# A change to a kernel

A Trainium2 kernel in Tile for eight cores. Each change is traced through the code before it is run; then its result is given, and at the end why.

## The inputs

From the reference program:

~~~python
kernel_name = 'mk_pixart_resid_d1_seqx_r4_3f8715'
~~~

The reference program's inputs, by name, type and shape, before any split over the cores:

~~~text
x: bfloat16 [16, 128, 256]
ctx_1024: bfloat16 [16, 128, 256]
condB_tau: bfloat16 [16]
fside_BxS2_0: bfloat16 [16, 128]
L0_xcond_Wq: bfloat16 [256, 256]
L0_xcond_bq: bfloat16 [256]
L0_xcond_Wk: bfloat16 [256, 256]
L0_xcond_bk: bfloat16 [256]
L0_xcond_Wv: bfloat16 [256, 256]
L0_xcond_bv: bfloat16 [256]
L0_xcond_Wo: bfloat16 [256, 256]
L0_xcond_bo: bfloat16 [256]
L0_ffn_W1: bfloat16 [8, 256, 1024]
L0_ffn_b1: bfloat16 [8, 1024]
L0_ffn_W2: bfloat16 [8, 1024, 256]
L0_ffn_b2: bfloat16 [8, 256]
L0_ffn_Wr: bfloat16 [256, 8]
L0_ffn_br: bfloat16 [8]
~~~

## The kernel

This version passes the check below.

~~~python
import concourse.bass as bass
from concourse import mybir
from concourse.masks import make_identity
BF = mybir.dt.bfloat16
F32 = mybir.dt.float32
AF = mybir.ActivationFunctionType
OP = mybir.AluOpType
AX = mybir.AxisListType
def input_shard_spec():
    c = ("core_a", "core_b", "hbm")
    return {
        "x": (c, None, None),
        "ctx_1024": (c, None, None),
        "condB_tau": (c,),
        "fside_BxS2_0": (c, None),
    }
def kernel(tc, ins, outs):
    nc = tc.nc
    out = outs[0]
    x_d, ctx_d = ins["x"], ins["ctx_1024"]
    with (
        tc.sbuf_pool(name="const", bufs=1) as cp,
        tc.sbuf_pool(name="work", bufs=2) as wp,
        tc.tile_pool(name="ps", bufs=8, space=bass.MemoryType.PSUM) as pp,
    ):
        def psum(shape, dt=F32):
            return pp.tile(shape, dt, name="ps", tag="ps")
        ctx = cp.tile([128, 2, 256], BF, name="ctx")
        x = cp.tile([128, 2, 256], BF, name="x")
        nc.sync.dma_start(out=ctx[:], in_=ctx_d[:, :, :].rearrange("b s d -> s b d"))
        nc.scalar.dma_start(out=x[:], in_=x_d[:, :, :].rearrange("b s d -> s b d"))
        W = {}
        for n, eng in (("k", nc.sync), ("q", nc.scalar), ("v", nc.sync), ("o", nc.scalar)):
            W[n] = cp.tile([128, 2, 256], BF, name="W" + n)
            eng.dma_start(out=W[n][:], in_=ins["L0_xcond_W" + n][:, :].rearrange("(t p) i -> p t i", p=128))
        tau = cp.tile([128, 2], BF, name="tau")
        nc.gpsimd.dma_start(out=tau[:], in_=ins["condB_tau"][:].unsqueeze(0).broadcast_to([128, 2]))
        ident = cp.tile([128, 128], BF, name="ident")
        make_identity(nc, ident[:])
        ones1 = cp.tile([1, 128], BF, name="ones1")
        nc.vector.memset(ones1[:], 1.0)
        aq_l = cp.tile([2, 16, 32], BF, name="aq_l")
        ak_l = cp.tile([2, 16, 32], BF, name="ak_l")
        aq_r = cp.tile([2, 2, 128], BF, name="aq_r")
        ak_r = cp.tile([2, 2, 128], BF, name="ak_r")
        for t in (aq_l, ak_l):
            nc.vector.memset(t[:], 0.0)
            nc.vector.memset(t[:, :, 16:17], 1.0)
            nc.vector.memset(t[0:1, :, 16:17], 0.0)
        nc.vector.memset(ak_l[0:1, :, 17:18], -1.0)
        nc.vector.memset(aq_r[:], 4.0)
        nc.vector.memset(ak_r[:], 4.0)
        nc.gpsimd.dma_start(out=aq_l[0:1, :, 0:16], in_=ins["L0_xcond_bq"][:].rearrange("(o h c) -> o h c", o=1, c=16))
        nc.gpsimd.dma_start(out=ak_l[0:1, :, 0:16], in_=ins["L0_xcond_bk"][:].rearrange("(o h c) -> o h c", o=1, c=16))
        nc.gpsimd.dma_start(out=ak_r[1:2], in_=ins["fside_BxS2_0"][:, :].unsqueeze(0))
        nc.vector.tensor_copy(aq_r[0:1], tau[0:1, :].unsqueeze(2).broadcast_to([1, 2, 128]))
        nc.vector.tensor_scalar(aq_r[:], aq_r[:], 0.25, None, OP.mult)
        nc.vector.tensor_scalar(ak_r[:], ak_r[:], 0.25, None, OP.mult)
        bv = cp.tile([1, 256], BF, name="bv")
        bo = cp.tile([1, 256], BF, name="bo")
        nc.gpsimd.dma_start(out=bv[:], in_=ins["L0_xcond_bv"][:].unsqueeze(0))
        nc.gpsimd.dma_start(out=bo[:], in_=ins["L0_xcond_bo"][:].unsqueeze(0))
        b1r = cp.tile([64, 128], BF, name="b1r")
        nc.gpsimd.dma_start(out=b1r[:], in_=ins["L0_ffn_b1"][:, :].rearrange("e (j p) -> (e j) p", p=128))
        b2 = cp.tile([8, 256], BF, name="b2")
        nc.gpsimd.dma_start(out=b2[:], in_=ins["L0_ffn_b2"][:, :])
        wr = cp.tile([128, 2, 8], BF, name="wr")
        nc.gpsimd.dma_start(out=wr[:], in_=ins["L0_ffn_Wr"][:, :].rearrange("(t p) e -> p t e", p=128))
        br = cp.tile([1, 8], BF, name="br")
        nc.gpsimd.dma_start(out=br[:], in_=ins["L0_ffn_br"][:].unsqueeze(0))
        w1, w2 = [], []
        for e in range(8):
            a = cp.tile([128, 2, 1024], BF, name=f"w1_{e}")
            nc.sync.dma_start(out=a[:], in_=ins["L0_ffn_W1"][e].rearrange("(k p) n -> p k n", p=128))
            w1.append(a)
            b = cp.tile([128, 8, 256], BF, name=f"w2_{e}")
            nc.sync.dma_start(out=b[:], in_=ins["L0_ffn_W2"][e].rearrange("(j p) d -> p j d", p=128))
            w2.append(b)
        mhalf = cp.tile([128, 2], F32, name="mhalf")
        nc.vector.memset(mhalf[:], -0.5)
        def stats(src, b, mv):
            st = wp.tile([128, 6], F32, name="st")
            nc.vector.bn_stats(st[:], src)
            nc.vector.bn_aggr(mv[:, b, :], st[:])
        def rstd_of(mv, rs):
            nc.vector.tensor_scalar(rs[:], mv[:, :, 1], 1e-5, None, OP.add)
            nc.gpsimd.tensor_tensor(rs[:], rs[:], mhalf[:], OP.pow)
        mv1 = cp.tile([128, 2, 2], F32, name="mv1")
        rs1 = cp.tile([128, 2], F32, name="rs1")
        for b in range(2):
            stats(x[:, b, :], b, mv1)
        rstd_of(mv1, rs1)
        rt1 = cp.tile([128, 2], F32, name="rt1")
        nc.vector.scalar_tensor_tensor(rt1[:], rs1[:], 0.25, tau[:], OP.mult, OP.mult)
        xs = cp.tile([128, 2, 256], BF, name="xs")
        for b in range(2):
            nc.vector.tensor_scalar(xs[:, b, :], x[:, b, :], mv1[:, b, 0:1], rt1[:, b : b + 1], OP.subtract, OP.mult)
        def transp(src, dst_fn, eng):
            ps = psum([128, 2, 256], BF)
            for kt in range(2):
                for t in range(2):
                    nc.tensor.transpose(ps[:, kt, t * 128 : (t + 1) * 128], src[:, t, kt * 128 : (kt + 1) * 128], ident[:])
            dst_fn(ps)
        wkT = cp.tile([128, 2, 16, 32], BF, name="wkT")
        wqT = cp.tile([128, 2, 16, 32], BF, name="wqT")
        nc.gpsimd.memset(wkT[:], 0.0)
        nc.gpsimd.memset(wqT[:], 0.0)
        wvT = cp.tile([128, 2, 256], BF, name="wvT")
        woT = cp.tile([128, 2, 256], BF, name="woT")
        ctxT = cp.tile([128, 2, 256], BF, name="ctxT")
        xsT = cp.tile([128, 2, 256], BF, name="xsT")
        def padcopy(dst, eng):
            def f(ps):
                for kt in range(2):
                    eng(out=dst[:, kt, :, 0:16], in_=ps[:, kt, :].rearrange("p (h c) -> p h c", c=16))
            return f
        vcopy = nc.vector.tensor_copy
        acopy = nc.scalar.copy
        transp(ctx, lambda ps: acopy(out=ctxT[:], in_=ps[:]), None)
        transp(W["k"], padcopy(wkT, acopy), None)
        transp(W["q"], padcopy(wqT, acopy), None)
        transp(xs, lambda ps: vcopy(out=xsT[:], in_=ps[:]), None)
        transp(W["v"], lambda ps: acopy(out=wvT[:], in_=ps[:]), None)
        transp(W["o"], lambda ps: acopy(out=woT[:], in_=ps[:]), None)
        qt = cp.tile([128, 4, 256], BF, name="qt")
        kt_ = cp.tile([128, 4, 256], BF, name="kt")
        for dst, wT, src, al, ar, cpy in ((kt_, wkT, ctxT, ak_l, ak_r, vcopy), (qt, wqT, xsT, aq_l, aq_r, acopy)):
            for o2 in range(2):
                ps = psum([128, 2, 256])
                for o in range(2):
                    ot = o2 * 2 + o
                    sl = slice(ot * 4, ot * 4 + 4)
                    nc.tensor.matmul(ps[:, o, :], lhsT=al[:, sl, :], rhs=ar[:], start=True, stop=False)
                    for k in range(2):
                        nc.tensor.matmul(ps[:, o, :], lhsT=wT[:, k, sl, :], rhs=src[:, k, :], start=False, stop=(k == 1))
                cpy(out=dst[:, o2 * 2 : o2 * 2 + 2, :], in_=ps[:])
        va = cp.tile([128, 2, 16, 17], BF, name="va")
        nc.gpsimd.memset(va[:, :, :, 16:17], 1.0)
        for b in range(2):
            ps = psum([128, 16, 16])
            nc.tensor.matmul(ps[:], lhsT=ones1[:], rhs=bv[:], start=True, stop=False)
            for k in range(2):
                nc.tensor.matmul(ps[:], lhsT=ctxT[:, k, b * 128 : b * 128 + 128], rhs=wvT[:, k, :], start=False, stop=(k == 1))
            vcopy(out=va[:, b, :, 0:16], in_=ps[:])
        x2 = cp.tile([128, 2, 256], F32, name="x2")
        msp = cp.tile([128, 2, 4, 4, 32], BF, name="msp")
        nc.gpsimd.memset(msp[:], 0.0)
        for b in range(2):
            tb = slice(b * 128, b * 128 + 128)
            pa = psum([128, 4, 128])
            nc.tensor.matmul(pa[:], lhsT=ident[:], rhs=qt[:, :, tb], start=True, stop=False, skip_group_check=True)
            for j in range(4):
                ps = psum([128, 4, 128])
                r = slice(32 * j, 32 * j + 32)
                for ot in range(4):
                    nc.tensor.matmul(ps[:, ot, :], lhsT=qt[r, ot, tb], rhs=kt_[r, ot, tb], start=True, stop=True)
                with nc.allow_low_precision(reason="row max in bf16"):
                    nc.vector.tensor_reduce(out=msp[:, b, :, j, 17], in_=ps[:], axis=AX.X, op=OP.max)
            for ot in range(4):
                nc.tensor.matmul(pa[:, ot, :], lhsT=msp[:, b, ot], rhs=ident[:], start=False, stop=True, skip_group_check=True)
            qa = wp.tile([128, 4, 128], BF, name="qa")
            acopy(out=qa[:], in_=pa[:])
            po = psum([128, 16, 17])
            for j in range(4):
                ps = psum([128, 4, 128])
                r = slice(32 * j, 32 * j + 32)
                for ot in range(4):
                    nc.tensor.matmul(ps[:, ot, :], lhsT=kt_[r, ot, tb], rhs=qa[r, ot, :], start=True, stop=True)
                pt = wp.tile([128, 4, 128], BF, name="pt", bufs=4)
                nc.scalar.activation(pt[:], ps[:], AF.Exp)
                for ot in range(4):
                    h = ot * 4 + j
                    nc.tensor.matmul(po[:, h, :], lhsT=pt[:, ot, :], rhs=va[:, b, h, :], start=True, stop=True)
            rec = wp.tile([128, 16], F32, name="rec")
            nc.vector.reciprocal(rec[:], po[:, :, 16])
            at = wp.tile([128, 16, 16], BF, name="at")
            nc.vector.tensor_tensor(at[:], po[:, :, 0:16], rec[:].unsqueeze(2).broadcast_to([128, 16, 16]), OP.mult)
            pt_ = psum([128, 2, 128], BF)
            for k in range(2):
                nc.tensor.transpose(pt_[:, k, :], at[:].rearrange("p h c -> p (h c)")[:, k * 128 : k * 128 + 128], ident[:])
            atT = wp.tile([128, 2, 128], BF, name="atT")
            vcopy(out=atT[:], in_=pt_[:])
            pr = psum([128, 256])
            nc.tensor.matmul(pr[:], lhsT=ones1[:], rhs=bo[:], start=True, stop=False)
            for k in range(2):
                nc.tensor.matmul(pr[:], lhsT=atT[:, k, :], rhs=woT[:, k, :], start=False, stop=(k == 1))
            nc.vector.tensor_tensor(x2[:, b, :], pr[:], x[:, b, :], OP.add)
        mv2 = cp.tile([128, 2, 2], F32, name="mv2")
        rs2 = cp.tile([128, 2], F32, name="rs2")
        for b in range(2):
            stats(x2[:, b, :], b, mv2)
        rstd_of(mv2, rs2)
        xl = cp.tile([128, 2, 256], BF, name="xl")
        for b in range(2):
            nc.vector.tensor_scalar(xl[:, b, :], x2[:, b, :], mv2[:, b, 0:1], rs2[:, b : b + 1], OP.subtract, OP.mult)
        xlT = cp.tile([128, 2, 256], BF, name="xlT")
        transp(xl, lambda ps: vcopy(out=xlT[:], in_=ps[:]), None)
        wgt = cp.tile([128, 2, 8], F32, name="wgt")
        wT = cp.tile([8, 256], BF, name="wT")
        wb = cp.tile([128, 2, 8], BF, name="wb")
        for b in range(2):
            pl = psum([128, 8])
            nc.tensor.matmul(pl[:], lhsT=ones1[:], rhs=br[:], start=True, stop=False)
            for k in range(2):
                nc.tensor.matmul(pl[:], lhsT=xlT[:, k, b * 128 : b * 128 + 128], rhs=wr[:, k, :], start=False, stop=(k == 1))
            mx = wp.tile([128, 8], F32, name="mx")
            nc.vector.max(mx[:], pl[:])
            nm = wp.tile([128, 1], F32, name="nm")
            nc.vector.tensor_scalar(nm[:], mx[:, 0:1], -1.0, None, OP.mult)
            ex = wp.tile([128, 8], F32, name="ex")
            nc.scalar.activation(ex[:], pl[:], AF.Exp, bias=nm[:])
            em = wp.tile([128, 8], F32, name="em")
            nc.vector.scalar_tensor_tensor(em[:], pl[:], mx[:, 1:2], ex[:], OP.is_ge, OP.mult)
            sm = wp.tile([128, 1], F32, name="sm")
            nc.vector.reduce_sum(sm[:], em[:], axis=AX.X)
            nc.vector.reciprocal(sm[:], sm[:])
            nc.vector.tensor_scalar(wgt[:, b, :], em[:], sm[:], None, OP.mult)
            vcopy(out=wb[:, b, :], in_=wgt[:, b, :])
        pw = psum([8, 256], BF)
        for b in range(2):
            nc.tensor.transpose(pw[:, b * 128 : b * 128 + 128], wb[:, b, :], ident[:])
        vcopy(out=wT[:], in_=pw[:])
        pb = psum([128, 64], BF)
        nc.tensor.transpose(pb[:], b1r[:], ident[0:64, 0:64])
        b1T = cp.tile([128, 64], F32, name="b1T")
        vcopy(out=b1T[:], in_=pb[:])
        acc = cp.tile([128, 2, 256], F32, name="acc")
        for b in range(2):
            pc = psum([128, 256])
            nc.tensor.matmul(pc[:], lhsT=wT[:, b * 128 : b * 128 + 128], rhs=b2[:], start=True, stop=True)
            nc.vector.tensor_tensor(acc[:, b, :], pc[:], x2[:, b, :], OP.add)
        ob = cp.tile([128, 2, 256], BF, name="ob")
        for e in range(8):
            h = wp.tile([128, 8, 256], BF, name="h")
            for j2 in range(4):
                ps = psum([128, 2, 256])
                for jj in range(2):
                    j = j2 * 2 + jj
                    for k in range(2):
                        nc.tensor.matmul(ps[:, jj, :], lhsT=w1[e][:, k, j * 128 : j * 128 + 128], rhs=xlT[:, k, :], start=(k == 0), stop=(k == 1))
                    nc.scalar.activation(h[:, j, :], ps[:, jj, :], AF.Gelu_apprx_tanh, bias=b1T[:, e * 8 + j : e * 8 + j + 1])
            for b in range(2):
                py = psum([128, 256])
                for j in range(8):
                    nc.tensor.matmul(py[:], lhsT=h[:, j, b * 128 : b * 128 + 128], rhs=w2[e][:, j, :], start=(j == 0), stop=(j == 7))
                dst = ob if e == 7 else acc
                nc.vector.scalar_tensor_tensor(dst[:, b, :], py[:], wgt[:, b, e : e + 1], acc[:, b, :], OP.mult, OP.add)
        every = cp.tile([128, 8, 512], BF, name="every")
        with tc.collective(replica_groups=[list(range(8))], shared_outs=[every[:]], sems=1) as cc:
            (recv,) = cc.sems
            inc = cc.remote_dma_broadcast_einops(every[:], ob[:].rearrange("p b d -> p (b d)"), remote_sem=recv, repeat="R p f -> S p R f")
            cc.wait_inc(recv, 16, acquire=[every[:]])
        nc.sync.dma_start(
            out=out[:, :, :].rearrange("(r b) s d -> s r b d", b=2),
            in_=every[:].rearrange("p r (b d) -> p r b d", b=2),
        )
~~~

## The check

Each version is built for the chip and then run in the instruction-level simulator with its race detector on. The run must end, and the outputs must be finite and agree with the reference within bounds. A version can fail by a data race, a semaphore race, a deadlock, NaN or inf, wrong values, a read of memory that it has not written, or a refusal by the build. The simulator fills memory that was never written with NaN and refuses most reads of bytes that still belong to an earlier tile. Tile gives a tile its slot at its first write; tiles of one tag take their slots in the order in which the code first writes them, while other ready work may be reordered; a deadlock over slots is found when the kernel is built.

## Change 1, to the kernel above

~~~diff
--- before.py
+++ after.py
@@ -3,9 +3,13 @@
 from concourse.masks import make_identity
 BF = mybir.dt.bfloat16
 F32 = mybir.dt.float32
+F16 = mybir.dt.float16
+I32 = mybir.dt.int32
+U32 = mybir.dt.uint32
 AF = mybir.ActivationFunctionType
 OP = mybir.AluOpType
 AX = mybir.AxisListType
+ET = mybir.EngineType
 def input_shard_spec():
     c = ("core_a", "core_b", "hbm")
     return {
@@ -16,241 +20,459 @@
     }
 def kernel(tc, ins, outs):
     nc = tc.nc
-    out = outs[0]
-    x_d, ctx_d = ins["x"], ins["ctx_1024"]
     with (
         tc.sbuf_pool(name="const", bufs=1) as cp,
         tc.sbuf_pool(name="work", bufs=2) as wp,
-        tc.tile_pool(name="ps", bufs=8, space=bass.MemoryType.PSUM) as pp,
+        tc.tile_pool(name="ps", bufs=1, space=bass.MemoryType.PSUM) as pp,
+        tc.manual_schedule(engines={ET.PE, ET.DVE, ET.Activation, ET.Pool, ET.SP}),
     ):
-        def psum(shape, dt=F32):
-            return pp.tile(shape, dt, name="ps", tag="ps")
-        ctx = cp.tile([128, 2, 256], BF, name="ctx")
-        x = cp.tile([128, 2, 256], BF, name="x")
-        nc.sync.dma_start(out=ctx[:], in_=ctx_d[:, :, :].rearrange("b s d -> s b d"))
-        nc.scalar.dma_start(out=x[:], in_=x_d[:, :, :].rearrange("b s d -> s b d"))
-        W = {}
-        for n, eng in (("k", nc.sync), ("q", nc.scalar), ("v", nc.sync), ("o", nc.scalar)):
-            W[n] = cp.tile([128, 2, 256], BF, name="W" + n)
-            eng.dma_start(out=W[n][:], in_=ins["L0_xcond_W" + n][:, :].rearrange("(t p) i -> p t i", p=128))
-        tau = cp.tile([128, 2], BF, name="tau")
-        nc.gpsimd.dma_start(out=tau[:], in_=ins["condB_tau"][:].unsqueeze(0).broadcast_to([128, 2]))
-        ident = cp.tile([128, 128], BF, name="ident")
-        make_identity(nc, ident[:])
-        ones1 = cp.tile([1, 128], BF, name="ones1")
-        nc.vector.memset(ones1[:], 1.0)
-        aq_l = cp.tile([2, 16, 32], BF, name="aq_l")
-        ak_l = cp.tile([2, 16, 32], BF, name="ak_l")
-        aq_r = cp.tile([2, 2, 128], BF, name="aq_r")
-        ak_r = cp.tile([2, 2, 128], BF, name="ak_r")
-        for t in (aq_l, ak_l):
-            nc.vector.memset(t[:], 0.0)
-            nc.vector.memset(t[:, :, 16:17], 1.0)
-            nc.vector.memset(t[0:1, :, 16:17], 0.0)
-        nc.vector.memset(ak_l[0:1, :, 17:18], -1.0)
-        nc.vector.memset(aq_r[:], 4.0)
-        nc.vector.memset(ak_r[:], 4.0)
-        nc.gpsimd.dma_start(out=aq_l[0:1, :, 0:16], in_=ins["L0_xcond_bq"][:].rearrange("(o h c) -> o h c", o=1, c=16))
-        nc.gpsimd.dma_start(out=ak_l[0:1, :, 0:16], in_=ins["L0_xcond_bk"][:].rearrange("(o h c) -> o h c", o=1, c=16))
-        nc.gpsimd.dma_start(out=ak_r[1:2], in_=ins["fside_BxS2_0"][:, :].unsqueeze(0))
-        nc.vector.tensor_copy(aq_r[0:1], tau[0:1, :].unsqueeze(2).broadcast_to([1, 2, 128]))
-        nc.vector.tensor_scalar(aq_r[:], aq_r[:], 0.25, None, OP.mult)
-        nc.vector.tensor_scalar(ak_r[:], ak_r[:], 0.25, None, OP.mult)
-        bv = cp.tile([1, 256], BF, name="bv")
-        bo = cp.tile([1, 256], BF, name="bo")
-        nc.gpsimd.dma_start(out=bv[:], in_=ins["L0_xcond_bv"][:].unsqueeze(0))
-        nc.gpsimd.dma_start(out=bo[:], in_=ins["L0_xcond_bo"][:].unsqueeze(0))
-        b1r = cp.tile([64, 128], BF, name="b1r")
-        nc.gpsimd.dma_start(out=b1r[:], in_=ins["L0_ffn_b1"][:, :].rearrange("e (j p) -> (e j) p", p=128))
-        b2 = cp.tile([8, 256], BF, name="b2")
-        nc.gpsimd.dma_start(out=b2[:], in_=ins["L0_ffn_b2"][:, :])
-        wr = cp.tile([128, 2, 8], BF, name="wr")
-        nc.gpsimd.dma_start(out=wr[:], in_=ins["L0_ffn_Wr"][:, :].rearrange("(t p) e -> p t e", p=128))
-        br = cp.tile([1, 8], BF, name="br")
-        nc.gpsimd.dma_start(out=br[:], in_=ins["L0_ffn_br"][:].unsqueeze(0))
-        w1, w2 = [], []
-        for e in range(8):
-            a = cp.tile([128, 2, 1024], BF, name=f"w1_{e}")
-            nc.sync.dma_start(out=a[:], in_=ins["L0_ffn_W1"][e].rearrange("(k p) n -> p k n", p=128))
-            w1.append(a)
-            b = cp.tile([128, 8, 256], BF, name=f"w2_{e}")
-            nc.sync.dma_start(out=b[:], in_=ins["L0_ffn_W2"][e].rearrange("(j p) d -> p j d", p=128))
-            w2.append(b)
-        mhalf = cp.tile([128, 2], F32, name="mhalf")
-        nc.vector.memset(mhalf[:], -0.5)
-        def stats(src, b, mv):
-            st = wp.tile([128, 6], F32, name="st")
-            nc.vector.bn_stats(st[:], src)
-            nc.vector.bn_aggr(mv[:, b, :], st[:])
-        def rstd_of(mv, rs):
-            nc.vector.tensor_scalar(rs[:], mv[:, :, 1], 1e-5, None, OP.add)
-            nc.gpsimd.tensor_tensor(rs[:], rs[:], mhalf[:], OP.pow)
-        mv1 = cp.tile([128, 2, 2], F32, name="mv1")
-        rs1 = cp.tile([128, 2], F32, name="rs1")
+        body(tc, nc, ins, outs[0], cp, wp, pp)
+def body(tc, nc, ins, out, cp, wp, pp):
+    nbuf = {"A": 2, "B": 4, "C": 2}
+    def psum(tag, shape, dt=F32):
+        return pp.tile(shape, dt, name="ps" + tag, tag=tag, bufs=nbuf[tag])
+    def sb(name, shape, dt=BF):
+        return cp.tile(shape, dt, name=name)
+    vcopy = nc.vector.tensor_copy
+    acopy = nc.scalar.copy
+    mm = nc.tensor.matmul
+    def zero(eng, ap):
+        eng.memset(ap.bitcast(U32), 0)
+    x, ctx = sb("x", [128, 2, 256]), sb("ctx", [128, 2, 256])
+    W = {n: sb("W" + n, [128, 2, 256]) for n in "qkvo"}
+    def loadw(eng, n):
+        eng.dma_start(out=W[n][:], in_=ins["L0_xcond_W" + n][:, :].rearrange("(t p) i -> p t i", p=128))
+    nc.sync.dma_start(out=x[:], in_=ins["x"][:, :, :].rearrange("b s d -> s b d"))
+    nc.scalar.dma_start(out=ctx[:], in_=ins["ctx_1024"][:, :, :].rearrange("b s d -> s b d"))
+    loadw(nc.sync, "k")
+    loadw(nc.scalar, "q")
+    loadw(nc.sync, "v")
+    loadw(nc.scalar, "o")
+    bvb = sb("bvb", [128, 256])
+    nc.sync.dma_start(out=bvb[:], in_=ins["L0_xcond_bv"][:].unsqueeze(0).broadcast_to([128, 256]))
+    nc.scalar.preload_act_table_set("natural_log_exp_and_others")
+    warm = sb("warm", [128, 512])
+    zero(nc.vector, warm[:])
+    ones = sb("ones", [128, 128])
+    nc.vector.memset(ones[:], 1.0)
+    aug = sb("aug", [128, 2, 16, 32])
+    augr = sb("augr", [128, 2, 2, 128])
+    zero(nc.vector, aug[:])
+    nc.vector.memset(aug[0:2, :, :, 16:17], 1.0)
+    nc.vector.memset(aug[0:1, :, :, 16:17], 0.0)
+    zero(nc.vector, augr[:])
+    nc.vector.memset(augr[0:2], 1.0)
+    bop = sb("bop", [128, 256])
+    zero(nc.vector, bop[:])
+    wkT = sb("wkT", [128, 2, 16, 32])
+    wqT = sb("wqT", [128, 2, 16, 32])
+    zero(nc.vector, wkT[:])
+    zero(nc.vector, wqT[:])
+    tau = sb("tau", [128, 2])
+    nc.gpsimd.dma_start(out=tau[:], in_=ins["condB_tau"][:].unsqueeze(0).broadcast_to([128, 2]))
+    ident = sb("ident", [128, 128])
+    nc.gpsimd.affine_select(out=ident[:], in_=ones[:], pattern=[[1, 128]], compare_op=OP.is_equal, fill=0.0, base=0, channel_multiplier=-1)
+    nc.gpsimd.dma_start(out=aug[0:1, 0, :, 0:16], in_=ins["L0_xcond_bq"][:].rearrange("(o h c) -> o h c", o=1, c=16))
+    nc.gpsimd.dma_start(out=aug[0:1, 1, :, 0:16], in_=ins["L0_xcond_bk"][:].rearrange("(o h c) -> o h c", o=1, c=16))
+    dl = sb("dl", [2, 2, 128])
+    nc.gpsimd.dma_start(out=dl[1:2], in_=ins["fside_BxS2_0"][:, :].unsqueeze(0))
+    nc.gpsimd.dma_start(out=bop[0:1, :], in_=ins["L0_xcond_bo"][:].unsqueeze(0))
+    wr = sb("wr", [128, 2, 8])
+    nc.gpsimd.dma_start(out=wr[:], in_=ins["L0_ffn_Wr"][:, :].rearrange("(t p) e -> p t e", p=128))
+    brb = sb("brb", [128, 8])
+    nc.gpsimd.dma_start(out=brb[:], in_=ins["L0_ffn_br"][:].unsqueeze(0).broadcast_to([128, 8]))
+    b1r = sb("b1r", [128, 128])
+    zero(nc.gpsimd, b1r[64:128])
+    nc.gpsimd.dma_start(out=b1r[0:64], in_=ins["L0_ffn_b1"][:, :].rearrange("e (j p) -> (e j) p", p=128))
+    b2 = sb("b2", [8, 256])
+    nc.gpsimd.dma_start(out=b2[:], in_=ins["L0_ffn_b2"][:, :])
+    w1, w2 = [], []
+    for e in range(8):
+        a = sb(f"w1_{e}", [128, 2, 1024])
+        nc.sync.dma_start(out=a[:], in_=ins["L0_ffn_W1"][e].rearrange("(k p) n -> p k n", p=128))
+        w1.append(a)
+        b = sb(f"w2_{e}", [128, 8, 256])
+        nc.sync.dma_start(out=b[:], in_=ins["L0_ffn_W2"][e].rearrange("(j p) d -> p j d", p=128))
+        w2.append(b)
+    pw_ = psum("C", [128, 512])
+    for i in range(6):
+        mm(pw_[:], lhsT=warm[:, 0:128], rhs=warm[:], start=True, stop=True)
+    mv1 = sb("mv1", [128, 2, 2], F32)
+    lv1 = sb("lv1", [128, 2], F32)
+    rs1 = sb("rs1", [128, 2], F32)
+    rt1 = sb("rt1", [128, 2], F32)
+    eps = sb("eps", [128, 1], F32)
+    nc.vector.memset(eps[:], 1e-5)
+    xs = sb("xs", [128, 2, 256])
+    for b in range(2):
+        st = wp.tile([128, 6], F32, name="st")
+        nc.vector.bn_stats(st[:], x[:, b, :])
+        nc.vector.bn_aggr(mv1[:, b, :], st[:])
+    nc.scalar.activation(lv1[:], mv1[:, :, 1], AF.Ln, bias=eps[:])
+    nc.scalar.activation(rs1[:], lv1[:], AF.Exp, scale=-0.5)
+    ctxT, xsT = sb("ctxT", [128, 2, 256]), sb("xsT", [128, 2, 256])
+    wvT, woT = sb("wvT", [128, 2, 256]), sb("woT", [128, 2, 256])
+    def transp(src, tag):
+        ps = psum(tag, [128, 2, 256], BF)
+        for kt in range(2):
+            for t in range(2):
+                nc.tensor.transpose(ps[:, kt, t * 128 : (t + 1) * 128], src[:, t, kt * 128 : (kt + 1) * 128], ident[:])
+        return ps
+    def pad(dst, ps, cpy):
+        for kt in range(2):
+            cpy(out=dst[:, kt, :, 0:16], in_=ps[:, kt, :].rearrange("p (h c) -> p h c", c=16))
+    p_ctx = transp(ctx, "A")
+    p_wk = transp(W["k"], "B")
+    p_wq = transp(W["q"], "B")
+    vcopy(out=ctxT[:], in_=p_ctx[:])
+    pad(wkT, p_wk, acopy)
+    nc.vector.scalar_tensor_tensor(rt1[:], rs1[:], 0.25, tau[:], OP.mult, OP.mult)
+    for b in range(2):
+        nc.vector.tensor_scalar(xs[:, b, :], x[:, b, :], mv1[:, b, 0:1], rt1[:, b : b + 1], OP.subtract, OP.mult)
+    pad(wqT, p_wq, acopy)
+    nc.vector.tensor_scalar(augr[0:2, 1], dl[:], 0.25, None, OP.mult)
+    nc.vector.memset(augr[0:1, 1], 1.0)
+    nc.vector.tensor_scalar(augr[0:1, 0], tau[0:1, :].unsqueeze(2).broadcast_to([1, 2, 128]), 0.25, None, OP.mult)
+    qt, kt_ = sb("qt", [128, 4, 256]), sb("kt", [128, 4, 256])
+    def proj(i, wT, src, dst, tags, cpys):
+        for o2 in range(2):
+            ps = psum(tags[o2], [128, 2, 256])
+            for o in range(2):
+                sl = slice((o2 * 2 + o) * 4, (o2 * 2 + o) * 4 + 4)
+                mm(ps[:, o, :], lhsT=aug[:, i, sl, :], rhs=augr[:, i], start=True, stop=False)
+                for k in range(2):
+                    mm(ps[:, o, :], lhsT=wT[:, k, sl, :], rhs=src[:, k, :], start=False, stop=(k == 1))
+            cpys[o2](out=dst[:, o2 * 2 : o2 * 2 + 2, :], in_=ps[:])
+    p_xs = transp(xs, "A")
+    vcopy(out=xsT[:], in_=p_xs[:])
+    proj(1, wkT, ctxT, kt_, "BB", (acopy, vcopy))
+    proj(0, wqT, xsT, qt, "BB", (vcopy, acopy))
+    groups = [(b, j) for b in range(2) for j in range(4)]
+    msp = sb("msp", [128, 2, 4, 4])
+    nones = sb("nones", [128, 128])
+    nc.vector.memset(nones[:], -1.0)
+    S, T, PO, PT = {}, {}, {}, {}
+    va = sb("va", [128, 2, 16, 17])
+    def score(g, tag, l, r, dct):
+        b, j = groups[g]
+        ps = psum(tag, [128, 4, 128])
+        rows = slice(32 * j, 32 * j + 32)
+        tb = slice(b * 128, b * 128 + 128)
+        for o in range(4):
+            mm(ps[:, o, :], lhsT=l[rows, o, tb], rhs=r[rows, o, tb], start=(o == 0), stop=(o == 3), skip_group_check=True)
+        dct[g] = ps
+    def scores(g):
+        score(g, "B", qt, kt_, S)
+    def scoresT(g):
+        score(g, "A", kt_, qt, T)
+    def rowmax(g):
+        b, j = groups[g]
+        with nc.allow_low_precision(reason="row max in bf16"):
+            nc.vector.tensor_reduce(out=msp[:, b, j, :], in_=S[g][:], axis=AX.X, op=OP.max)
+    def submax(g, eng):
+        b, j = groups[g]
+        dg = wp.tile([128, 4, 128], BF, name="dg", bufs=3)
+        eng.tensor_tensor(
+            dg[:], ident[:].unsqueeze(1).broadcast_to([128, 4, 128]),
+            msp[:, b, j, :].unsqueeze(2).broadcast_to([128, 4, 128]), OP.mult)
+        mm(T[g][:], lhsT=nones[:], rhs=dg[:], start=False, stop=True, skip_group_check=True)
+        pt = wp.tile([128, 4, 128], BF, name="pt", bufs=4)
+        nc.scalar.activation(pt[:], T[g][:], AF.Exp)
+        PT[g] = pt
+    def pv(g):
+        b, j = groups[g]
+        if j == 0:
+            PO[b] = psum("C", [128, 16, 17])
+        for o in range(4):
+            h = o * 4 + j
+            mm(PO[b][:, h, :], lhsT=PT[g][:, o, :], rhs=va[:, b, h, :], start=True, stop=True)
+    for g in range(4):
+        scores(g)
+    scoresT(0)
+    scoresT(1)
+    p_wv = transp(W["v"], "C")
+    p_wo = transp(W["o"], "C")
+    acopy(out=wvT[:], in_=p_wv[:])
+    for b in range(2):
+        nc.gpsimd.memset(va[:, b, :, 16:17], 1.0)
+    acopy(out=woT[:], in_=p_wo[:])
+    pvs = []
+    for b in range(2):
+        ps = psum("C", [128, 256])
+        for k in range(2):
+            mm(ps[:], lhsT=ctxT[:, k, b * 128 : b * 128 + 128], rhs=wvT[:, k, :], start=(k == 0), stop=(k == 1))
+        pvs.append(ps)
+    rowmax(0)
+    for b in range(2):
+        nc.vector.tensor_tensor(va[:, b, :, 0:16], pvs[b][:].rearrange("p (h c) -> p h c", c=16), bvb[:].rearrange("p (h c) -> p h c", c=16), OP.add)
+    for g in range(8):
+        if g + 1 < 8:
+            rowmax(g + 1)
+        submax(g, nc.vector if g == 7 else nc.gpsimd)
+        if g >= 1:
+            pv(g - 1)
+        if g + 2 < 8:
+            scoresT(g + 2)
+        if g + 4 < 8:
+            scores(g + 4)
+    pv(7)
+    tri = sb("tri", [128, 128])
+    nc.gpsimd.affine_select(out=tri[:], in_=ones[:], pattern=[[1, 128]], compare_op=OP.is_ge, fill=0.0, base=0, channel_multiplier=-1)
+    iota8 = sb("iota8", [128, 8], F32)
+    nc.gpsimd.iota(iota8[:], pattern=[[1, 8]], base=0, channel_multiplier=0, allow_small_or_imprecise_dtypes=True)
+    iota256 = sb("iota256", [128, 256])
+    nc.gpsimd.iota(iota256[:], pattern=[[1, 256]], base=1, channel_multiplier=0, allow_small_or_imprecise_dtypes=True)
+    iota512 = sb("iota512", [128, 512], F16)
+    nc.gpsimd.iota(iota512[:], pattern=[[1, 512]], base=1, channel_multiplier=0, allow_small_or_imprecise_dtypes=True)
+    row0 = sb("row0", [128, 128])
+    zero(nc.gpsimd, row0[:])
+    nc.gpsimd.memset(row0[0:1], 1.0)
+    o256 = sb("o256", [128, 128])
+    nc.gpsimd.memset(o256[:], 1.0 / 256.0)
+    pm = psum("B", [128, 2, 8])
+    for k in range(2):
+        mm(pm[:, 0, :], lhsT=o256[:], rhs=wr[:, k, :], start=(k == 0), stop=(k == 1))
+    wrc = sb("wrc", [128, 2, 8], F32)
+    pb = psum("B", [128, 2, 8], BF)
+    for k in range(2):
+        nc.tensor.transpose(pb[:, k, :], b2[:, k * 128 : k * 128 + 128], ident[0:8, 0:8])
+    b2T = sb("b2T", [128, 2, 8], F32)
+    x2 = sb("x2", [128, 2, 256], F32)
+    x2T = sb("x2T", [128, 2, 2, 128], F32)
+    mv2 = sb("mv2", [128, 2, 2], F32)
+    lv2 = sb("lv2", [128, 2], F32)
+    rs2 = sb("rs2", [128, 2], F32)
+    xl = sb("xl", [128, 2, 256])
+    lg = sb("lg", [128, 2, 8], F32)
+    mx = sb("mx", [128, 2, 8], F32)
+    ix = sb("ix", [128, 2, 8], U32)
+    AT, PR, PX = {}, {}, {}
+    def norm(b):
+        po = PO[b]
+        rec = wp.tile([128, 16], F32, name="rec")
+        nc.vector.reciprocal(rec[:], po[:, :, 16])
+        at = wp.tile([128, 256], BF, name="at")
+        nc.vector.tensor_tensor(at[:].rearrange("p (h c) -> p h c", c=16), po[:, :, 0:16], rec[:].unsqueeze(2).broadcast_to([128, 16, 16]), OP.mult)
+        pt_ = psum("B", [128, 2, 128], BF)
+        for k in range(2):
+            nc.tensor.transpose(pt_[:, k, :], at[:, k * 128 : k * 128 + 128], ident[:])
+        AT[b] = pt_
+    def outproj0(b):
+        pr = psum("A", [128, 256])
+        mm(pr[:], lhsT=row0[:], rhs=bop[:], start=True, stop=False)
+        mm(pr[:], lhsT=ident[:], rhs=x[:, b, :], start=False, stop=False)
+        PR[b] = pr
+    def outproj1(b):
+        atT = wp.tile([128, 2, 128], BF, name="atT")
+        vcopy(out=atT[:], in_=AT[b][:])
+        pr = PR[b]
+        for k in range(2):
+            mm(pr[:], lhsT=atT[:, k, :], rhs=woT[:, k, :], start=False, stop=(k == 1))
+        px = psum("B", [128, 2, 128])
+        for d in range(2):
+            ds_ = slice(d * 128, d * 128 + 128)
+            mm(px[:, d, :], lhsT=bop[:, ds_], rhs=row0[:], start=True, stop=False)
+            mm(px[:, d, :], lhsT=x[:, b, ds_], rhs=ident[:], start=False, stop=False)
+            for k in range(2):
+                mm(px[:, d, :], lhsT=woT[:, k, ds_], rhs=atT[:, k, :], start=False, stop=(k == 1))
+        PX[b] = px
+        acopy(out=x2T[:, b], in_=px[:])
+        pl = psum("B", [128, 8])
+        for k in range(2):
+            mm(pl[:], lhsT=x2T[:, b, k, :], rhs=wrc[:, k, :], start=(k == 0), stop=(k == 1))
+        st = wp.tile([128, 6], F32, name="st")
+        nc.vector.bn_stats(st[:], pr[:])
+        nc.vector.bn_aggr(mv2[:, b, :], st[:])
+        nc.scalar.activation(lv2[:, b : b + 1], mv2[:, b, 1:2], AF.Ln, bias=eps[:])
+        nc.scalar.activation(rs2[:, b : b + 1], lv2[:, b : b + 1], AF.Exp, scale=-0.5)
+        acopy(out=x2[:, b, :], in_=pr[:])
+        return pl
+    def logits(b, pl):
+        nc.vector.scalar_tensor_tensor(lg[:, b, :], pl[:], rs2[:, b : b + 1], brb[:], OP.mult, OP.add)
+        nc.vector.max(mx[:, b, :], lg[:, b, :])
+        nc.vector.max_index(ix[:, b, :], mx[:, b, :], lg[:, b, :])
+    def ln2(b):
+        nc.vector.tensor_scalar(xl[:, b, :], PR[b][:], mv2[:, b, 0:1], rs2[:, b : b + 1], OP.subtract, OP.mult)
+    outproj0(0)
+    norm(0)
+    outproj0(1)
+    nc.vector.tensor_tensor(wrc[:], wr[:], pm[:, 0:1, :].broadcast_to([128, 2, 8]), OP.subtract)
+    pl0 = outproj1(0)
+    norm(1)
+    pl1 = outproj1(1)
+    logits(0, pl0)
+    ln2(0)
+    vcopy(out=b2T[:], in_=pb[:])
+    logits(1, pl1)
+    ixf = sb("ixf", [128, 2, 2], F32)
+    vcopy(out=ixf[:], in_=ix[:, :, 0:2])
+    hot = sb("hot", [128, 2, 2, 2, 8])
+    io_b = iota8[:].unsqueeze(1).unsqueeze(1).broadcast_to([128, 2, 2, 8])
+    ix_b = ixf[:].unsqueeze(3).broadcast_to([128, 2, 2, 8])
+    nc.vector.tensor_tensor(hot[:, :, :, 0, :], io_b, ix_b, OP.is_equal)
+    nc.vector.tensor_tensor(hot[:, :, :, 1, :], io_b, ix_b, OP.is_gt)
+    hs = sb("hs", [128, 2, 2, 8])
+    nc.vector.tensor_tensor(hs[:], hot[:, :, 0], hot[:, :, 1], OP.add)
+    ln2(1)
+    dd = sb("dd", [128, 2], F32)
+    nc.vector.tensor_tensor(dd[:], mx[:, :, 1], mx[:, :, 0], OP.subtract)
+    ex = sb("ex", [128, 2], F32)
+    nc.scalar.activation(ex[:], dd[:], AF.Exp)
+    junk = sb("junk", [128, 1], F32)
+    nc.scalar.activation(junk[:], eps[:], AF.Gelu_apprx_tanh)
+    pc = psum("B", [128, 4, 16])
+    hs2 = hs[:].rearrange("p b g e -> p b (g e)")
+    mm(pc[:, 2, :], lhsT=ones[:], rhs=hs2[:, 0], start=True, stop=False)
+    mm(pc[:, 2, :], lhsT=ones[:], rhs=hs2[:, 1], start=False, stop=True)
+    mm(pc[:, 0, :], lhsT=tri[:], rhs=hs2[:, 0], start=True, stop=True)
+    mm(pc[:, 1, :], lhsT=tri[:], rhs=hs2[:, 1], start=True, stop=False)
+    mm(pc[:, 1, :], lhsT=ones[:], rhs=hs2[:, 0], start=False, stop=True)
+    ci = sb("ci", [1, 16], I32)
+    nc.vector.tensor_scalar(ci[:, 0:8], pc[0:1, 2, 0:8], 1.0, None, OP.max)
+    vcopy(out=ci[:, 8:16], in_=pc[0:1, 2, 8:16])
+    posm = sb("posm", [128, 2, 8], F32)
+    nc.vector.tensor_tensor(posm[:], pc[:, 0:2, 0:8], hs[:, :, 0, :], OP.mult)
+    offs = sb("offs", [128, 8], F32)
+    vcopy(out=offs[:], in_=pc[:, 2, 8:16])
+    why = "counts and prefix sums of 256 tokens' two experts each"
+    _, cnt = nc.values_load_multi_w_load_instructions(
+        ci[0:1, 0:8], engines=[ET.PE, ET.Activation, ET.DVE], min_val=1, max_val=256, skip_runtime_bounds_check_because=why)
+    _, off = nc.values_load_multi_w_load_instructions(
+        ci[0:1, 8:16], engines=[ET.DVE], min_val=0, max_val=512, skip_runtime_bounds_check_because=why)
+    t1 = [nc.tensor.shape_register(3 * e) for e in range(8)]
+    tb_ = [nc.tensor.shape_register(3 * e + 1) for e in range(8)]
+    t2 = [nc.tensor.shape_register(3 * e + 2) for e in range(8)]
+    a2 = [nc.scalar.shape_register(e) for e in range(8)]
+    v1 = [nc.vector.shape_register(2 * e) for e in range(8)]
+    v2 = [nc.vector.shape_register(2 * e + 1) for e in range(8)]
+    def const_regs(eng, vals):
+        r = {}
+        for v in vals:
+            r[v] = eng.alloc_register(f"c{v}")
+            eng.reg_mov(r[v], v)
+        return r
+    cT = const_regs(nc.tensor, (1, 2, 256))
+    cA = const_regs(nc.scalar, (1, 2, 256))
+    cV = const_regs(nc.vector, (1, 2, 256))
+    def s1(c, n):
+        return [(c[1], n), (c[1], c[1]), (c[1], c[1]), (c[1], c[1])]
+    def s2(c, n):
+        return [(c[1], n), (c[256], c[2]), (c[1], c[1]), (c[1], c[1])]
+    def sbc(c, n):
+        return [(0, n), (c[1], c[2]), (c[1], c[1]), (c[1], c[1])]
+    pgm = sb("pgm", [128, 8, 2, 256])
+    def onehot(e, eng):
         for b in range(2):
-            stats(x[:, b, :], b, mv1)
-        rstd_of(mv1, rs1)
-        rt1 = cp.tile([128, 2], F32, name="rt1")
-        nc.vector.scalar_tensor_tensor(rt1[:], rs1[:], 0.25, tau[:], OP.mult, OP.mult)
-        xs = cp.tile([128, 2, 256], BF, name="xs")
-        for b in range(2):
-            nc.vector.tensor_scalar(xs[:, b, :], x[:, b, :], mv1[:, b, 0:1], rt1[:, b : b + 1], OP.subtract, OP.mult)
-        def transp(src, dst_fn, eng):
-            ps = psum([128, 2, 256], BF)
-            for kt in range(2):
-                for t in range(2):
-                    nc.tensor.transpose(ps[:, kt, t * 128 : (t + 1) * 128], src[:, t, kt * 128 : (kt + 1) * 128], ident[:])
-            dst_fn(ps)
-        wkT = cp.tile([128, 2, 16, 32], BF, name="wkT")
-        wqT = cp.tile([128, 2, 16, 32], BF, name="wqT")
-        nc.gpsimd.memset(wkT[:], 0.0)
-        nc.gpsimd.memset(wqT[:], 0.0)
-        wvT = cp.tile([128, 2, 256], BF, name="wvT")
-        woT = cp.tile([128, 2, 256], BF, name="woT")
-        ctxT = cp.tile([128, 2, 256], BF, name="ctxT")
-        xsT = cp.tile([128, 2, 256], BF, name="xsT")
-        def padcopy(dst, eng):
-            def f(ps):
-                for kt in range(2):
-                    eng(out=dst[:, kt, :, 0:16], in_=ps[:, kt, :].rearrange("p (h c) -> p h c", c=16))
-            return f
-        vcopy = nc.vector.tensor_copy
-        acopy = nc.scalar.copy
-        transp(ctx, lambda ps: acopy(out=ctxT[:], in_=ps[:]), None)
-        transp(W["k"], padcopy(wkT, acopy), None)
-        transp(W["q"], padcopy(wqT, acopy), None)
-        transp(xs, lambda ps: vcopy(out=xsT[:], in_=ps[:]), None)
-        transp(W["v"], lambda ps: acopy(out=wvT[:], in_=ps[:]), None)
-        transp(W["o"], lambda ps: acopy(out=woT[:], in_=ps[:]), None)
-        qt = cp.tile([128, 4, 256], BF, name="qt")
-        kt_ = cp.tile([128, 4, 256], BF, name="kt")
-        for dst, wT, src, al, ar, cpy in ((kt_, wkT, ctxT, ak_l, ak_r, vcopy), (qt, wqT, xsT, aq_l, aq_r, acopy)):
-            for o2 in range(2):
-                ps = psum([128, 2, 256])
-                for o in range(2):
-                    ot = o2 * 2 + o
-                    sl = slice(ot * 4, ot * 4 + 4)
-                    nc.tensor.matmul(ps[:, o, :], lhsT=al[:, sl, :], rhs=ar[:], start=True, stop=False)
-                    for k in range(2):
-                        nc.tensor.matmul(ps[:, o, :], lhsT=wT[:, k, sl, :], rhs=src[:, k, :], start=False, stop=(k == 1))
-                cpy(out=dst[:, o2 * 2 : o2 * 2 + 2, :], in_=ps[:])
-        va = cp.tile([128, 2, 16, 17], BF, name="va")
-        nc.gpsimd.memset(va[:, :, :, 16:17], 1.0)
-        for b in range(2):
-            ps = psum([128, 16, 16])
-            nc.tensor.matmul(ps[:], lhsT=ones1[:], rhs=bv[:], start=True, stop=False)
-            for k in range(2):
-                nc.tensor.matmul(ps[:], lhsT=ctxT[:, k, b * 128 : b * 128 + 128], rhs=wvT[:, k, :], start=False, stop=(k == 1))
-            vcopy(out=va[:, b, :, 0:16], in_=ps[:])
-        x2 = cp.tile([128, 2, 256], F32, name="x2")
-        msp = cp.tile([128, 2, 4, 4, 32], BF, name="msp")
-        nc.gpsimd.memset(msp[:], 0.0)
-        for b in range(2):
-            tb = slice(b * 128, b * 128 + 128)
-            pa = psum([128, 4, 128])
-            nc.tensor.matmul(pa[:], lhsT=ident[:], rhs=qt[:, :, tb], start=True, stop=False, skip_group_check=True)
-            for j in range(4):
-                ps = psum([128, 4, 128])
-                r = slice(32 * j, 32 * j + 32)
-                for ot in range(4):
-                    nc.tensor.matmul(ps[:, ot, :], lhsT=qt[r, ot, tb], rhs=kt_[r, ot, tb], start=True, stop=True)
-                with nc.allow_low_precision(reason="row max in bf16"):
-                    nc.vector.tensor_reduce(out=msp[:, b, :, j, 17], in_=ps[:], axis=AX.X, op=OP.max)
-            for ot in range(4):
-                nc.tensor.matmul(pa[:, ot, :], lhsT=msp[:, b, ot], rhs=ident[:], start=False, stop=True, skip_group_check=True)
-            qa = wp.tile([128, 4, 128], BF, name="qa")
-            acopy(out=qa[:], in_=pa[:])
-            po = psum([128, 16, 17])
-            for j in range(4):
-                ps = psum([128, 4, 128])
-                r = slice(32 * j, 32 * j + 32)
-                for ot in range(4):
-                    nc.tensor.matmul(ps[:, ot, :], lhsT=kt_[r, ot, tb], rhs=qa[r, ot, :], start=True, stop=True)
-                pt = wp.tile([128, 4, 128], BF, name="pt", bufs=4)
-                nc.scalar.activation(pt[:], ps[:], AF.Exp)
-                for ot in range(4):
-                    h = ot * 4 + j
-                    nc.tensor.matmul(po[:, h, :], lhsT=pt[:, ot, :], rhs=va[:, b, h, :], start=True, stop=True)
-            rec = wp.tile([128, 16], F32, name="rec")
-            nc.vector.reciprocal(rec[:], po[:, :, 16])
-            at = wp.tile([128, 16, 16], BF, name="at")
-            nc.vector.tensor_tensor(at[:], po[:, :, 0:16], rec[:].unsqueeze(2).broadcast_to([128, 16, 16]), OP.mult)
-            pt_ = psum([128, 2, 128], BF)
-            for k in range(2):
-                nc.tensor.transpose(pt_[:, k, :], at[:].rearrange("p h c -> p (h c)")[:, k * 128 : k * 128 + 128], ident[:])
-            atT = wp.tile([128, 2, 128], BF, name="atT")
-            vcopy(out=atT[:], in_=pt_[:])
-            pr = psum([128, 256])
-            nc.tensor.matmul(pr[:], lhsT=ones1[:], rhs=bo[:], start=True, stop=False)
-            for k in range(2):
-                nc.tensor.matmul(pr[:], lhsT=atT[:, k, :], rhs=woT[:, k, :], start=False, stop=(k == 1))
-            nc.vector.tensor_tensor(x2[:, b, :], pr[:], x[:, b, :], OP.add)
-        mv2 = cp.tile([128, 2, 2], F32, name="mv2")
-        rs2 = cp.tile([128, 2], F32, name="rs2")
-        for b in range(2):
-            stats(x2[:, b, :], b, mv2)
-        rstd_of(mv2, rs2)
-        xl = cp.tile([128, 2, 256], BF, name="xl")
-        for b in range(2):
-            nc.vector.tensor_scalar(xl[:, b, :], x2[:, b, :], mv2[:, b, 0:1], rs2[:, b : b + 1], OP.subtract, OP.mult)
-        xlT = cp.tile([128, 2, 256], BF, name="xlT")
-        transp(xl, lambda ps: vcopy(out=xlT[:], in_=ps[:]), None)
-        wgt = cp.tile([128, 2, 8], F32, name="wgt")
-        wT = cp.tile([8, 256], BF, name="wT")
-        wb = cp.tile([128, 2, 8], BF, name="wb")
-        for b in range(2):
-            pl = psum([128, 8])
-            nc.tensor.matmul(pl[:], lhsT=ones1[:], rhs=br[:], start=True, stop=False)
-            for k in range(2):
-                nc.tensor.matmul(pl[:], lhsT=xlT[:, k, b * 128 : b * 128 + 128], rhs=wr[:, k, :], start=False, stop=(k == 1))
-            mx = wp.tile([128, 8], F32, name="mx")
-            nc.vector.max(mx[:], pl[:])
-            nm = wp.tile([128, 1], F32, name="nm")
-            nc.vector.tensor_scalar(nm[:], mx[:, 0:1], -1.0, None, OP.mult)
-            ex = wp.tile([128, 8], F32, name="ex")
-            nc.scalar.activation(ex[:], pl[:], AF.Exp, bias=nm[:])
-            em = wp.tile([128, 8], F32, name="em")
-            nc.vector.scalar_tensor_tensor(em[:], pl[:], mx[:, 1:2], ex[:], OP.is_ge, OP.mult)
-            sm = wp.tile([128, 1], F32, name="sm")
-            nc.vector.reduce_sum(sm[:], em[:], axis=AX.X)
-            nc.vector.reciprocal(sm[:], sm[:])
-            nc.vector.tensor_scalar(wgt[:, b, :], em[:], sm[:], None, OP.mult)
-            vcopy(out=wb[:, b, :], in_=wgt[:, b, :])
-        pw = psum([8, 256], BF)
-        for b in range(2):
-            nc.tensor.transpose(pw[:, b * 128 : b * 128 + 128], wb[:, b, :], ident[:])
-        vcopy(out=wT[:], in_=pw[:])
-        pb = psum([128, 64], BF)
-        nc.tensor.transpose(pb[:], b1r[:], ident[0:64, 0:64])
-        b1T = cp.tile([128, 64], F32, name="b1T")
-        vcopy(out=b1T[:], in_=pb[:])
-        acc = cp.tile([128, 2, 256], F32, name="acc")
-        for b in range(2):
-            pc = psum([128, 256])
-            nc.tensor.matmul(pc[:], lhsT=wT[:, b * 128 : b * 128 + 128], rhs=b2[:], start=True, stop=True)
-            nc.vector.tensor_tensor(acc[:, b, :], pc[:], x2[:, b, :], OP.add)
-        ob = cp.tile([128, 2, 256], BF, name="ob")
-        for e in range(8):
-            h = wp.tile([128, 8, 256], BF, name="h")
-            for j2 in range(4):
-                ps = psum([128, 2, 256])
-                for jj in range(2):
-                    j = j2 * 2 + jj
-                    for k in range(2):
-                        nc.tensor.matmul(ps[:, jj, :], lhsT=w1[e][:, k, j * 128 : j * 128 + 128], rhs=xlT[:, k, :], start=(k == 0), stop=(k == 1))
-                    nc.scalar.activation(h[:, j, :], ps[:, jj, :], AF.Gelu_apprx_tanh, bias=b1T[:, e * 8 + j : e * 8 + j + 1])
+            eng.tensor_scalar(pgm[:, e, b, :], iota256[:], posm[:, b, e : e + 1], None, OP.is_equal)
+    yb = [sb(f"yb{i}", [128, 2, 256]) for i in range(2)]
+    for t in yb:
+        zero(nc.gpsimd, t[:])
+    ys = sb("ys", [128, 2, 768])
+    XG, H = {}, {}
+    def gather(e):
+        nc.tensor.move_shape([t1[e], tb_[e], t2[e]], [s1(cT, cnt[e]), sbc(cT, cnt[e]), s2(cT, cnt[e])])
+        nc.vector.move_shape([v1[e], v2[e]], [s1(cV, cnt[e]), s2(cV, cnt[e])])
+        px = psum("A", [128, 2, 256])
+        for k in range(2):
             for b in range(2):
-                py = psum([128, 256])
-                for j in range(8):
-                    nc.tensor.matmul(py[:], lhsT=h[:, j, b * 128 : b * 128 + 128], rhs=w2[e][:, j, :], start=(j == 0), stop=(j == 7))
-                dst = ob if e == 7 else acc
-                nc.vector.scalar_tensor_tensor(dst[:, b, :], py[:], wgt[:, b, e : e + 1], acc[:, b, :], OP.mult, OP.add)
-        every = cp.tile([128, 8, 512], BF, name="every")
-        with tc.collective(replica_groups=[list(range(8))], shared_outs=[every[:]], sems=1) as cc:
-            (recv,) = cc.sems
-            inc = cc.remote_dma_broadcast_einops(every[:], ob[:].rearrange("p b d -> p (b d)"), remote_sem=recv, repeat="R p f -> S p R f")
-            cc.wait_inc(recv, 16, acquire=[every[:]])
-        nc.sync.dma_start(
-            out=out[:, :, :].rearrange("(r b) s d -> s r b d", b=2),
-            in_=every[:].rearrange("p r (b d) -> p r b d", b=2),
-        )
+                mm(px[:, k, :].shape_from_register(t1[e]), lhsT=xl[:, b, k * 128 : k * 128 + 128],
+                   rhs=pgm[:, e, b, :].shape_from_register(t1[e]), start=(b == 0), stop=(b == 1))
+        xg = wp.tile([128, 2, 256], BF, name="xg", bufs=3)
+        vcopy(out=xg[:].shape_from_register(v2[e]), in_=px[:].shape_from_register(v2[e]))
+        XG[e] = xg
+    def mlp1(e):
+        nc.scalar.move_shape([a2[e]], [s2(cA, cnt[e])])
+        h = wp.tile([128, 8, 256], BF, name="h")
+        xg = XG[e]
+        for j2 in range(4):
+            ps = psum("B", [128, 2, 256])
+            c = e * 8 + j2 * 2
+            mm(ps[:].shape_from_register(t2[e]), lhsT=b1r[:],
+               rhs=ident[:, c : c + 2].unsqueeze(2).broadcast_to([128, 2, 256]).shape_from_register(tb_[e]),
+               start=True, stop=False, skip_group_check=True)
+            for jj in range(2):
+                j = j2 * 2 + jj
+                for k in range(2):
+                    mm(ps[:, jj, :].shape_from_register(t1[e]), lhsT=w1[e][:, k, j * 128 : j * 128 + 128],
+                       rhs=xg[:, k, :].shape_from_register(t1[e]), start=False, stop=(k == 1), skip_group_check=True)
+            nc.scalar.activation(h[:, j2 * 2 : j2 * 2 + 2, :].shape_from_register(a2[e]), ps[:].shape_from_register(a2[e]), AF.Gelu_apprx_tanh)
+        H[e] = h
+    def mlp2(e):
+        py = psum("C", [128, 2, 256])
+        h = H[e]
+        for dt in range(2):
+            for j in range(8):
+                mm(py[:, dt, :].shape_from_register(t1[e]), lhsT=w2[e][:, j, dt * 128 : dt * 128 + 128],
+                   rhs=h[:, j, :].shape_from_register(t1[e]), start=(j == 0), stop=(j == 7))
+        for dt in range(2):
+            nc.vector.tensor_scalar(yb[e % 2][:, dt, :].shape_from_register(v1[e]), py[:, dt, :].shape_from_register(v1[e]), b2T[:, dt, e : e + 1], None, OP.add)
+        vcopy(out=ys[:, :, bass.ds(off[e], 256)], in_=yb[e % 2][:])
+    wts = sb("wts", [128, 2, 2], F32)
+    pw = sb("pw", [128, 2, 512])
+    sw = sb("sw", [128, 4, 2, 128])
+    def weights():
+        cpos = sb("cpos", [128, 2, 8], F32)
+        nc.vector.tensor_tensor(cpos[:], pc[:, 0:2, 0:8], offs[:].unsqueeze(1).broadcast_to([128, 2, 8]), OP.add)
+        sp4 = sb("sp4", [128, 2, 2, 8], F32)
+        nc.vector.tensor_tensor(sp4[:], hot[:, :, :, 0, :], cpos[:].unsqueeze(2).broadcast_to([128, 2, 2, 8]), OP.mult)
+        sp = sb("sp", [128, 2, 2], F32)
+        nc.vector.tensor_reduce(out=sp[:], in_=sp4[:], axis=AX.X, op=OP.add)
+        nc.vector.tensor_scalar(dd[:], ex[:], 1.0, None, OP.add)
+        nc.vector.reciprocal(wts[:, :, 0], dd[:])
+        nc.vector.tensor_tensor(wts[:, :, 1], ex[:], wts[:, :, 0], OP.mult)
+        return sp
+    def weighted(b, sp):
+        pa_ = wp.tile([128, 512], BF, name="pwa")
+        pb_ = wp.tile([128, 512], BF, name="pwb")
+        nc.vector.tensor_scalar(pa_[:], iota512[:], sp[:, b, 0:1], wts[:, b, 0:1], OP.is_equal, OP.mult)
+        nc.vector.tensor_scalar(pb_[:], iota512[:], sp[:, b, 1:2], wts[:, b, 1:2], OP.is_equal, OP.mult)
+        nc.vector.tensor_tensor(pw[:, b, :], pa_[:], pb_[:], OP.add)
+    def turn_weights(c2):
+        pt2 = psum("A", [128, 2, 2, 128], BF)
+        for c in range(2):
+            for b in range(2):
+                i = c2 * 2 + c
+                nc.tensor.transpose(pt2[:, c, b, :], pw[:, b, i * 128 : i * 128 + 128], ident[:])
+        vcopy(out=sw[:, c2 * 2 : c2 * 2 + 2], in_=pt2[:])
+    onehot(0, nc.vector)
+    onehot(1, nc.vector)
+    gather(0)
+    sp = weights()
+    gather(1)
+    onehot(2, nc.vector)
+    mlp1(0)
+    for e in range(1, 8):
+        if e < 7:
+            gather(e + 1)
+        mlp1(e)
+        if e + 2 < 8:
+            onehot(e + 2, nc.vector)
+        if e in (2, 3):
+            weighted(e - 2, sp)
+        if e in (5, 6):
+            turn_weights(e - 5)
+        mlp2(e - 1)
+    mlp2(7)
+    yr = sb("yr", [128, 4, 256])
+    for c2 in range(2):
+        pt2 = psum("AB"[c2], [128, 2, 2, 128], BF)
+        for c in range(2):
+            for dt in range(2):
+                i = c2 * 2 + c
+                nc.tensor.transpose(pt2[:, c, dt, :], ys[:, dt, i * 128 : i * 128 + 128], ident[:])
+        (vcopy if c2 else acopy)(out=yr[:, c2 * 2 : c2 * 2 + 2], in_=pt2[:].rearrange("p c t f -> p c (t f)"))
+    ob = sb("ob", [128, 2, 256])
+    for b in range(2):
+        po = psum("C", [128, 256])
+        for c in range(4):
+            mm(po[:], lhsT=sw[:, c, b, :], rhs=yr[:, c, :], start=(c == 0), stop=(c == 3))
+        nc.vector.tensor_tensor(ob[:, b, :], po[:], x2[:, b, :], OP.add)
+    every = sb("every", [128, 8, 512])
+    with tc.collective(replica_groups=[list(range(8))], shared_outs=[every[:]], sems=1) as cc:
+        (recv,) = cc.sems
+        cc.remote_dma_broadcast_einops(every[:], ob[:].rearrange("p b d -> p (b d)"), remote_sem=recv, repeat="R p f -> S p R f")
+        cc.wait_inc(recv, 16, acquire=[every[:]])
+    nc.sync.dma_start(
+        out=out[:, :, :].rearrange("(r b) s d -> s r b d", b=2),
+        in_=every[:].rearrange("p r (b d) -> p r b d", b=2),
+    )
~~~

### Trace

1. Hunks in order.
 - New dtype and engine names; one `manual_schedule` over five engines; `body` is split out.
 - PSUM goes from one tag of 8 to tags A (2), B (4) and C (2), 8 banks in all.
 - Inputs: `aug`/`augr` replace the four small augmentation tiles. `dl` stages the side input. `bop`, `bvb`, `brb`, `b1r` (128 rows), `row0` and `warm` are new.
 - Rstd moves to Ln and Exp on ScalarE.
 - Attention computes S and its transpose T; the row max is subtracted by a diagonal matmul.
 - The router uses centred weights, `max_index`, prefix sums in `pc`, and counts loaded into registers.
 - The MoE gathers tokens by one-hot, runs with register shapes, writes `ys` at dynamic offsets, and recombines with `sw`.
 - The collective and the output store keep their form.

2. Tag C. `pw_` takes one bank and `p_wv` the other. `p_wo` reuses `pw_`, which only matmuls wrote. The two `pvs` tiles follow the `wvT` and `woT` copies, and PO[0] and PO[1] follow the two `va` adds. Does an allocation precede its predecessor's last read in issue order? `PO[0]` is first written in `pv(0)`, at trip g=1, after both adds. `py` of expert 0 comes after `norm(0)`. No cycle.

3. Tag A. `p_ctx` and `p_xs` are copied early, then T0 and T1. Trip g=0 runs `submax(0)`, whose Exp is T0's last read, then `scoresT(2)`. A middle trip, g=3, reads T3 before T5 is written. At g=5 T7 is written after T5 is read. PR[0] and PR[1] follow T6 and T7. `gather(0)` comes after `ln2(0)` and `ln2(1)`, so PR is finished with by then.

4. Tag B. `p_wk`, `p_wq` and four projection tiles are each copied, then S0 to S3. At g=0 `scores(4)` needs S0, read by `rowmax(0)` before the loop; at g=3 `scores(7)` needs S3, read by `rowmax(3)` in trip 2. After that come `pm`, `pb`, AT[0], px[0] and pl0. `pm` is read by the `wrc` subtraction, issued before `outproj1(0)`, so pl0 has a bank.

5. `pb` is read only by `vcopy(out=b2T[:], in_=pb[:])`, after `outproj1(1)`. Does that close a cycle? At `norm(1)` the live B tiles are `pb` and pl0; AT[0] is freed by the `atT` copy and px[0] by the `x2T` copy. AT[1] and px[1] take those two, and pl1 takes AT[1]'s bank after its copy. Peak demand is four, so free-slot allocation closes. A fixed rotation would instead hand `norm(1)` the bank of `pb`; the printed lines do not establish one.

6. Accumulation bits. A score bank uses `start=(o == 0)`, which clears the whole bank. The three later matmuls then overwrite their own columns, and the bits end set. `submax` adds `-msp` over all 512 columns with `start=False`. The Trainium skill's PSUM page states both halves of this: a first-flag matmul clears bits over the bank and quadrants, and a later one adds where bits are set. In `pc`, column group 2 is complete before group 0 starts, and group 0 before group 1; data of a finished group survives a cleared bit.

7. Subtraction algebra. `dg[q',o,q] = ident*msp`, so `nones.T @ dg` gives `-msp[q,o]` on every key row. T is key by query, so each column receives its own maximum. `PT` serves directly as lhsT for `va`. Correct.

8. The augmented rows. `aug` and `augr` are zeroed on all 128 rows before partial writes. For q, row 0 should be bias times tau/4 and row 1 ones. For k, row 0 should be ones and row 1 the side input over 4. Who writes `dl`?
 - `dl = sb("dl", [2, 2, 128])`
 - `nc.gpsimd.dma_start(out=dl[1:2], in_=ins["fside_BxS2_0"][:, :].unsqueeze(0))`
 
 Only partition 1 is written. No memset names `dl`.

9. Its reader is `nc.vector.tensor_scalar(augr[0:2, 1], dl[:], 0.25, None, OP.mult)`. `dl[:]` covers partitions 0 and 1, so 256 bf16 elements of partition 0 are read with no writer. No other tile in the const pool has the name `dl`, so `dl` has its own bytes. They hold the simulator's NaN fill.

10. Does a later line cancel this? `nc.vector.memset(augr[0:1, 1], 1.0)` follows on the same engine and replaces the resulting NaN row before any projection reads `augr`. The output values would therefore be right, but the read itself has already happened. The removed code filled its counterpart with `nc.vector.memset(ak_r[:], 4.0)` before the side DMA; that cover went with the removed block. By the stated check, a read of memory the kernel has not written can be a failure by itself.

11. MoE extents. Counts are clamped to 1..256. `s2` walks n columns of two rows stepped 256, inside `[128, 2, 256]`. `xg` and `h` are written for n columns and read for the same n. `yb` is zeroed, so the full 256-column copy reads finite bytes. `off` is at most 512, so `bass.ds(off[e], 256)` ends at 768, the width of `ys`. Each block reaches at least the next offset, so columns 0:512 are all written, and increasing e overwrites tails.

12. Work pool. `h` has two slots: `mlp1(e)` is issued after `mlp2(e-2)`. `xg` has three, and at most e-1, e and e+1 are live. `pt` has four, freed by `pv` one trip later. `pgm` of expert e+1 is built before its gather: `onehot(2)` before the loop, `onehot(3)` in trip 1. No read there outruns its writer.

13. Operand rules. `dg` is on GpSimd from SBUF operands only. `posm`, `cpos` and the logits use one PSUM input each. `b1r[64:128]` is zeroed, so the bias-selecting matmul reads initialised rows. The register-shape builder's own checks are not printed.

14. Weighing. The read of `dl` row 0 happens on every schedule, early, with no covering write; slot order, accumulation and extents close. If the checker tolerated garbage in a row that is then overwritten, the rest appears sound, and detection as NaN on the way is the nearest alternative. The forecast is an unwritten read at the `dl` scaling.

Verdict before the run: it reads memory that it has not written, or goes out of bounds (chance of passing: 27 in 100).

### Result

The version read memory that it had not written, or went out of bounds.

~~~text
concourse.bass_interp.WorkerFailure: Worker process crashed during simulation: 1 (exit code 1), 2 (exit code 1), 3 (exit code 1), 4 (exit code 1), 5 (exit code 1), 6 (exit code 1), 7 (exit code 1), 8 (exit code 1)
Worker 1 raised RuntimeError: Attempt to read data for sbuf tensor dl_143 (id: 22) accessed memory that's partially uninitialized
(The other workers' errors are in this exception's `raised`, and on stderr.)
~~~

## Trying a fix

Steps 8 to 10 found this fault: tensor `dl_143` (id 22), named by worker 1, is their `dl`, and "partially uninitialized" is its unwritten partition 0. The repair supplies that row alone, leaving the side DMA and the two-row scaling unchanged.

~~~diff
--- before.py
+++ after.py
@@ -76,4 +76,5 @@
     nc.gpsimd.dma_start(out=aug[0:1, 1, :, 0:16], in_=ins["L0_xcond_bk"][:].rearrange("(o h c) -> o h c", o=1, c=16))
     dl = sb("dl", [2, 2, 128])
+    nc.vector.memset(dl[0:1], 0.0)
     nc.gpsimd.dma_start(out=dl[1:2], in_=ins["fside_BxS2_0"][:, :].unsqueeze(0))
     nc.gpsimd.dma_start(out=bop[0:1, :], in_=ins["L0_xcond_bo"][:].unsqueeze(0))
~~~

Partition 0 is now zero and partition 1 comes from the DMA, so the scaling reads only written bytes, and the later memset still replaces row 0 with ones. The memset and DMA touch different partitions, and no slot is added. The crash came early, so later code is untested: register shapes, the dynamic offsets into `ys`, and two close router values chosen differently could still fail. Those risks keep the chance well below certainty. Chance of passing: 69 in 100.

The patched version passed the check.

The pass confirms that writing partition 0 of `dl` removes the unwritten read, and that no later fault stops this kernel in the simulator; the patched version was not run on a chip. The patch is one `memset` on VectorE and gives up no part of the change. It only quiets the check: the row it writes never reaches the output, because the later `memset` replaces the scaled row. The router and register-shape risks in the forecast did not materialise on these inputs.

## Why change 1 failed

The rule that decides the case comes from the stated check: a version can fail by a read of unwritten memory alone, whatever becomes of the result.

In the old kernel the counterpart `ak_r` was filled over both rows by `nc.vector.memset(ak_r[:], 4.0)` before its row DMA. That cover went when `dl` replaced it.

On a chip the values would not suffer: row 0 of the product is replaced by `nc.vector.memset(augr[0:1, 1], 1.0)`, which Tile orders after the scaling and before the projection matmuls that read `augr`. Only the checker objects (not run on a chip).

The trace in hindsight. The forecast was right, and steps 8 to 10 decided it.

Two side remarks are not exact. Step 13 puts `dg` on GpSimd, while `submax(g, nc.vector if g == 7 else nc.gpsimd)` builds the last one on VectorE, also from SBUF operands only. Step 11 calls the counts clamped to 1..256, while the `OP.max` line clamps only from below; the bound of 256 holds because each of the 256 tokens counts at most once for an expert.

Step 5 left the slot policy of tag B open, and step 13 the builder's checks on register shapes. The patched version keeps those lines and passed, so neither makes the build or the simulator refuse this kernel. The same pass bears out the slot, accumulation and extent conclusions of steps 2 to 7, 11 and 12 in the simulator, as far as its inputs reach.

To carry over. When a change adds a tile that is written only in part, compare the bytes written with the bytes that its readers take, even if a later line overwrites the result of the extra bytes.
